# A change to a kernel

A Trainium2 kernel in raw Bass. Each change is traced through the code before it is run; then its result is given, and at the end why.

## The inputs

From the reference program:

~~~python
kernel_name = 'mk_perceiver_d1_seqx_r8_638a38'
~~~

The reference program's inputs, by name, type and shape:

~~~text
x: float32 [128, 32, 256]
ctx_1024: float32 [128, 257, 128]
L0_xattn_Wq: float32 [256, 2048]
L0_xattn_Wk: float32 [128, 2048]
L0_xattn_Wv: float32 [128, 2048]
L0_xattn_Wo: float32 [2048, 256]
L0_xattn_gq: float32 [128]
L0_xattn_gk: float32 [128]
L0_attn_mu_x: float32 [256]
L0_attn_Wx1: float32 [256, 160]
L0_attn_Wx2: float32 [5, 32, 256]
L0_attn_Wr: float32 [256, 128]
L0_attn_Ww1: float32 [256, 64]
L0_attn_Ww2: float32 [64, 128]
L0_attn_bw: float32 [128]
L0_attn_Wk: float32 [256, 128]
L0_attn_Wv: float32 [256, 256]
L0_attn_Wg: float32 [256, 256]
L0_attn_bonus: float32 [32, 4]
L0_attn_gn_w: float32 [8]
L0_attn_gn_b: float32 [8]
L0_attn_Wo: float32 [256, 256]
L0_ffn_w_gate: float32 [1024, 256]
L0_ffn_w_up: float32 [1024, 256]
L0_ffn_w_down: float32 [256, 1024]
~~~

## The kernel

This version passes the check below. Parts that the changes do not touch are left out, as marked.

~~~python
from contextlib import ExitStack
import concourse.bass as bass
from concourse import mybir
F32=mybir.dt.float32; F32R=mybir.dt.float32r; BF16=mybir.dt.bfloat16; I32=mybir.dt.int32
ACT=mybir.ActivationFunctionType; ALU=mybir.AluOpType; AX=mybir.AxisListType
P=128
MAGIC = 12582912.0
EPS = 1e-5
def new_semaphore(nc, held, name):
    held.append(nc.alloc_semaphore(name))
    return held[-1]
def ge(eng, sem, val):
    if isinstance(val, int) and val <= 0: return
    eng.wait_ge(sem, val)
# ... lines 15 to 26 left out
def norms_and_products(nc, held, x_dram, ctx_dram, wq_dram, wk_dram, wv_dram, wo_dram, gq_dram, gk_dram, rk_dram, ct_dram, xT_dram, rq_dram,
                       qk_hi, qk_lo, qk_at, vo_hi, vo_lo, ident):
    B, SKV, C = ctx_dram.shape
    SQ, DIM = x_dram.shape[1:]
    SCALE = float(P) ** -0.5
    PARTS = wq_dram.shape[1] // 512
# ... lines 33 to 36 left out
    GROUPS = B // 4
    HALF = 4 * P
    CH = N // 2
    with ExitStack() as st:
# ... lines 41 to 48 left out
        wq, wo = sb("wq_raw", [P, 2, N], F32), sb("wo_raw", [P, H, DIM], F32)
        wk, wv = sb("wk_raw", [P, N], F32), sb("wv_raw", [P, N], F32)
        wk_hi, wk_hi_at = at("kn_wk_hi", [P, N], F32R)
        wk_lo, wk_lo_at = at("kn_wk_lo", [P, N], F32R)
        rows = [sb(f"kn_rows{i}", [P, 8, C], F32) for i in range(2)]
        ct_hi = [sb(f"kn_ct_hi{i}", [P, HALF], F32R) for i in range(2)]
        ct_lo = [sb(f"kn_ct_lo{i}", [P, HALF], F32R) for i in range(2)]
        (gram_hi, gram_hi_at), (gram_lo, gram_lo_at) = at("kn_gram_hi", [P, N], F32R), at("kn_gram_lo", [P, N], F32R)
        rows_hi = sb("kn_rows_hi", [P, C], F32R)
        twice = [sb(f"kn_twice{i}", [P, C], F32) for i in range(2)]
        sqS = [sb(f"kn_sqS{i}", [P, CH], F32) for i in range(3)]
        sqG = [sb(f"kn_sqG{i}", [P, CH], F32) for i in range(2)]
        half_sq = [sb(f"kn_half{i}", [P, CH // 2], F32) for i in range(4)]
        ssq = [sb(f"kn_ssq{i}", [P, 8 * H], F32) for i in range(2)]
        ms = sb("kn_ms", [P, 8 * H], F32)
        rk = [sb(f"kn_rk{i}", [P, 8 * H], F32) for i in range(2)]
        root = sb("kn_root", [P, 8 * H], F32)
        rough = sb("kn_rough", [P, 8 * H], F32)
        step = sb("kn_step", [P, 8 * H], F32)
        eps = sb("kn_eps", [P, 1], F32)
        mark = sb("kn_mark", [1, 4], F32)
        rkT = [sb(f"kn_rkT{i}", [P, P], F32) for i in range(2)]
        turned = pb("kn_turned", [P, HALF], F32)
        keys = [pb(f"kn_keys{i}", [P, CH], F32) for i in range(3)]
        rk_turned = pb("kn_rk_turned", [P, HALF], F32)
        wk_loaded, ident_ready, eps_ready = sem("wk_loaded"), sem("ident_ready"), sem("eps_ready")
        root_ready, rough_ready, step_ready = sem("root_ready"), sem("rough_ready"), sem("step_ready")
        rows_loaded = [sem(f"rows_loaded{i}") for i in range(2)]
        w_hi_ready, w_lo_ready = sem("w_hi_ready"), sem("w_lo_ready")
        wk_turned, wkT_ready, gram_filled, gram_hi_ready, gram_lo_ready = (sem(n) for n in ("wk_turned", "wkT_ready", "gram_filled", "gram_hi_ready", "gram_lo_ready"))
        rows_hi_ready, twice_ready = sem("rows_hi_ready"), sem("twice_ready")
        ct_turned, hi_ready, lo_ready = sem("ct_turned"), sem("hi_ready"), sem("lo_ready")
        keys_ready, s_ready, g_ready = sem("keys_ready"), sem("s_ready"), sem("g_ready")
        half_ready, ssq_ready = sem("half_ready"), sem("ssq_ready")
        ms_ready, rkt_ready, rkt_copied = sem("ms_ready"), sem("rkt_ready"), sem("rkt_copied")
        rkt_stored = [sem(f"rkt_stored{i}") for i in range(2)]
        stray_stored = sem("stray_stored")
# ... lines 86 to 91 stand in the diff
        BANKS = [u % 3 for u in range(30)] + [0, 1]
        def bank(j, n):
            return keys[BANKS[8 * j + n]]
        def taken(i, j, n):
            u = 8 * j + n
            d = next(d for d in range(1, 33) if BANKS[(u - d) % 32] == BANKS[u])
            v = u - d
            kinds = [UNITS[w % 8][0] for w in range(v % 32 + 1)]
            squares = kinds[-1] == "S"
            count = (24 if squares else 8) * (i - (v < 0)) + kinds.count(kinds[-1])
            return (s_ready if squares else g_ready), count
        def sums_column(j, k, c):
            t = 4 * (k % 2) + 2 * (j % 2) + k // 2
            return t * H + c * (H // 2)
        wq_hi, wq_lo = (t[:, :, :].rearrange("p h d -> p (h d)").rearrange("p (a n) -> p a n", a=2) for t in (vo_hi, vo_lo))
        room = qk_hi[:, :, :, :].rearrange("p a h i -> p (a h i)")
        x = [over(qk_at[0] + 4 * n * DIM, f"qn_x{n}", [P, DIM])[:, :] for n in range(4)]
        xln = [over(qk_at[0] + 4 * (4 + n) * DIM, f"qn_xln{n}", [P, DIM])[:, :] for n in range(2)]
        xT_hi, xT_lo = ([room[:, (6 + 2 * k + n) * DIM:(7 + 2 * k + n) * DIM] for n in range(2)] for k in range(2))
        qsq = [over(qk_at[1] + 4 * n * 512, f"qn_qsq{n}", [P, 512])[:, :] for n in range(4)]
        mhalf = sb("qn_mhalf", [P, H], F32)
        stats, mv = [sb(f"qn_stats{n}", [P, 6], F32) for n in range(2)], [sb(f"qn_mv{n}", [P, 2], F32) for n in range(4)]
        varx, rstd, shift = ([sb(f"qn_{v}{n}", [P, 1], F32) for n in range(4)] for v in ("varx", "rstd", "shift"))
        qss, q_ms = [sb(f"qn_qss{n}", [P, H], F32) for n in range(2)], sb("qn_ms", [P, H], F32)
        rq = sqG[0][:, 0:TILES * H].rearrange("p (t h) -> p t h", h=H)
        rq_rows = sqG[1][:, 0:TILES * H].rearrange("p (t g b) -> p t g b", t=TILES, b=4)
        wqT = [over(start, f"wqT{n}", [P, N])[:, :] for n, start in enumerate((wk_hi_at, wk_lo_at))]
        wkT, wvT = (over(start, n, [P, N])[:, :].rearrange("p (h i) -> p h i", h=H) for n, start in (("wkT", gram_hi_at), ("wvT", gram_lo_at)))
        gq, gk, gain = sb("pw_gq", [P, 1], F32), sb("pw_gk", [P, 1], F32), sb("pw_gain", [P, 1], F32)
        b_col = [turned, keys[1][:, 0:512]]
        b_q = [keys[2][:, 0:512], keys[2][:, 512:CH], keys[0][:, 0:512], keys[0][:, 512:CH]]
        b_w = [keys[1][:, 512:CH], rk_turned] + b_col + b_q
        const_ready, whi_ready, wlo_ready = sem("qn_const_ready"), sem("qn_whi_ready"), sem("qn_wlo_ready")
        x_loaded = [sem(f"qn_x_loaded{n}") for n in range(4)]
        xT_stored, rq_stored = [sem(f"qn_xT_stored{n}") for n in range(2)], sem("qn_rq_stored")
        stats_ready, mv_ready, norm_ready, xln_ready = sem("qn_stats_ready"), sem("qn_mv_ready"), sem("qn_norm_ready"), sem("qn_xln_ready")
# ... lines 128 to 138 left out
        def _(sp):
# ... lines 140 to 171 left out
            sp.dma_start(wq[:, :, :], wq_dram.rearrange("(a p) n -> p a n", p=P)).then_inc(wq_loaded, 16)
# ... lines 173 to 181 left out
            with sp.Fori(1, GROUPS // 2 - 1) as i:
# ... lines 183 to 186 left out
            store_columns(GROUPS // 2 - 1, 0)
            sp.wait_ge(ct_turned, 2 * (GROUPS - 2) + 2)
            sp.wait_ge(twice_ready, 2 * (GROUPS - 2) + 2)
            sp.dma_start(rows[0][0:B, 0, :], ctx_dram[:, 2 * P, :]).then_inc(rows_loaded[0], 16)
            store_rk(GROUPS // 2 - 2, 0)
            store_columns(GROUPS // 2 - 1, 1)
            store_rk(GROUPS // 2 - 2, 1)
            for t in range(8):
                queries(t)
                if t == 1:
                    store_rk(GROUPS // 2 - 1, 0)
            store_rk(GROUPS // 2 - 1, 1)
            sp.wait_ge(step_ready, 4 * GROUPS + 4)
# ... lines 200 to 210 left out
            sp.wait_ge(wq_loaded, 16)
            for s in range(2):
                sp.wait_ge(rkt_stored[s], 16 * 2 * (GROUPS // 2))
                sp.wait_ge(ct_stored[s], 32 * (HALVES // 2))
        @block.tensor
        def _(pe):
# ... lines 217 to 226 left out
            def products(out, a, terms):
                for w, first, last in terms:
                    for n in range(CH // 512):
                        mm = pe.matmul(out[:, n * 512:(n + 1) * 512], a[w[0]], w[1][:, n * 512:(n + 1) * 512], start=first, stop=last)
# ... lines 231 to 269 left out
            def body(i, first=False):
                for j in range(4):
                    turn(4 * i + j + 1, j + 1, 64 * (i + (j + 1) // 4) + 64)if not (j == 3) else turn(4 * i + 4, 0, loads_next(i))
                    project(i, j)
                    if j == 1 and not first:
# ... lines 275 to 290 left out
            def queries(t, c):
                m = PARTS * t + c
# ... lines 293 to 303 left out
            def products_of_weights():
                for n, (kind, k) in enumerate(STEPS):
# ... lines 306 to 311 left out
                    elif n == 1:
                        pe.wait_ge(rkt_copied, GROUPS)
                    elif n >= 4:
                        pe.wait_ge(qsq_ready, PARTS * (TILES - 1) + n - 3)
# ... lines 316 to 347 left out
            with pe.Fori(1, GROUPS // 2 - 1) as i:
                body(i)
            i = GROUPS // 2 - 1
# ... lines 351 to 359 left out
            for t in range(TILES):
                pe.wait_ge(xhi_ready, t + 1)
                pe.wait_ge(xlo_ready, t + 1)
                for c in range(PARTS):
# ... lines 364 to 370 left out
        def _(act):
# ... lines 372 to 376 left out
                ge(act, keys_ready, 8 * (m - 1))
                act.activation(ct_hi[j % 2][:, :], turned[:, :], ACT.Copy).then_inc(hi_ready, 1)
            def split_rows(m, j, loads):
                s, half = (j // 2) % 2, j % 2
                if half == 0:
                    act.wait_ge(rows_loaded[s], loads)
                ge(act, twice_ready, m)
                act.activation(rows_hi[:, :], rows[s][:, 4 * half, :], ACT.Copy).then_inc(rows_hi_ready, 1)
            def squares(m, j, q):
                kind, k, c = SQUARES[q]
                n = UNITS.index(SQUARES[q])
                act.wait_ge(keys_ready, 8 * m + n + 1)
                ge(act, *((half_ready, 6 * m - 1), (half_ready, 6 * m), (ssq_ready, 8 * m), (half_ready, 6 * m + 2), (half_ready, 6 * m + 3), (ssq_ready, 8 * m + 4))[q])
                act.activation(sqS[q % 3][:, :], bank(j, n)[:, :], ACT.Square).then_inc(s_ready, 1)
            def roots(g, s, sums, width=8 * H):
                act.wait_ge(ssq_ready, sums)
                ge(act, rough_ready, g)
                act.activation(root[:, 0:width], ssq[s][:, 0:width], ACT.Sqrt, bias=eps[:, 0:1], scale=1.0 / P).then_inc(root_ready, 1)
            def copy_rkt(g, s, stored):
                act.wait_ge(rkt_ready, g + 1)
                ge(act, rkt_stored[s], stored)
                act.activation(rkT[s][:, :], rk_turned[:, 0:P], ACT.Copy).then_inc(rkt_copied, 1)
            def normalise(t):
                n = t % 2
                act.wait_ge(norm_ready, 3 * (t + 1))
                ge(act, x_turned, t - 1)
                act.activation(xln[n], x[t % 4], ACT.Identity, bias=shift[t % 4][:, 0:1], scale=rstd[t % 4][:, 0:1]).then_inc(xln_ready, 1)
            def x_hi(t):
                n = t % 2
                act.wait_ge(x_turned, t + 1)
                ge(act, q_ready, PARTS * (t - 1))
                ge(act, xT_stored[n], 32 * (t // 2))
                act.activation(xT_hi[n], b_col[n][:, 0:DIM], ACT.Copy).then_inc(xhi_ready, 1)
            def square(t, c):
                m = PARTS * t + c
                act.wait_ge(q_ready, m + 1)
# ... lines 413 to 418 stand in the diff
                for j in range(4):
                    m = 4 * i + j
                    split_hi(m + 1, i, j + 1)
                    if not isinstance(m, int) or m + 1 < HALVES:
                        split_rows(m + 1, (j + 1) % 4, 64 * (i + (j + 1) // 4) + 64)
                    squares(m, j, 0)
                    if j == 0 and not first:
                        copy_rkt(2 * i - 2, 0, 32 * i - 32)
                    if j == 2 and not first:
                        copy_rkt(2 * i - 1, 1, 32 * i - 32)
                    for q in (1, 2, 3):
                        squares(m, j, q)
                    if j == 0 and not first:
                        roots(2 * i - 1, 1, 32 * i)
                    if j == 2:
# ... lines 434 to 439 stand in the diff
            split_hi(0, 0, 0)
            split_rows(0, 0, 64)
            for c in range(2):
                act.wait_ge(gram_filled, c + 1)
# ... lines 444 to 453 stand in the diff
            x_hi(0)
            m = HALVES
            for c in range(2):
                act.wait_ge(keys_ready, 8 * m + c + 1)
                act.wait_ge(half_ready, 6 * m)
                act.activation(sqS[c][:, :], keys[c][:, :], ACT.Square).then_inc(s_ready, 1)
            copy_rkt(GROUPS - 2, 0, 32 * (GROUPS // 2 - 1))
            for t in range(TILES):
                for c in range(PARTS):
                    square(t, c)
                    if c == (0 if t else 2) and t + 1 < TILES:
                        x_hi(t + 1)
                    if c == 1 and t + 2 < TILES:
                        normalise(t + 2)
                if t == 0:
                    roots(GROUPS - 1, 1, 16 * GROUPS)
                if t == 2:
                    roots(GROUPS, 0, 16 * GROUPS + 2, H)
                if t == 4:
                    copy_rkt(GROUPS - 1, 1, 32 * (GROUPS // 2 - 1))
            for n, (kind, k) in enumerate(STEPS):
                b = b_w[n % 8]
                if kind == "k":
                    continue
                act.wait_ge(filled, n + 1)
                if kind == "q":
                    out = wqT[k // 4][:, 4 * (k % 4) * P:4 * (k % 4 + 1) * P]
                if kind == "v":
                    out = wvT[:, 4 * k:4 * k + 4, :].rearrange("p h i -> p (h i)")
                if kind == "qk":
                    if k == 0:
                        for m in range(2):
                            act.wait_ge(xT_stored[m], 16 * TILES)
                    out = qk_hi[:, k // 4, 4 * (k % 4):4 * (k % 4) + 4, :].rearrange("p h i -> p (h i)")
                if kind == "vo":
# ... lines 489 to 491 left out
        def _(dve):
# ... lines 493 to 516 left out
            def sums(m, j, n):
                kind, k, c = UNITS[n]
                if n == 0 and j % 2 == 0:
                    before = m // 2 - 1 if isinstance(m, int) else sums_g[0]
# ... lines 521 to 537 left out
            def statistics(t):
                n = t % 2
                dve.wait_ge(x_loaded[t % 4], 16 * (t // 4 + 1))
                dve.bn_stats(stats[n][:, :], x[t % 4]).then_inc(stats_ready, 1)
                dve.wait_ge(stats_ready, t + 1)
                ge(dve, norm_ready, 3 * (t - 3))
                dve.bn_aggr(mv[t % 4][:, :], stats[n][:, :]).then_inc(mv_ready, 1)
            def x_lo(t):
                n = t % 2
                dve.wait_ge(xhi_ready, t + 1)
                ge(dve, q_ready, PARTS * (t - 1))
                ge(dve, xT_stored[n], 32 * (t // 2))
                dve.tensor_tensor(xT_lo[n], b_col[n][:, 0:DIM],
                                  xT_hi[n].bitcast(F32), ALU.subtract).then_inc(xlo_ready, 1)
            def query_sums(t, c):
                m = PARTS * t + c
                if c == 0:
                    ge(dve, rq_ready, 2 * (t - 2) + 1)
                dve.wait_ge(qsq_ready, m + 1)
                dve.tensor_reduce(qss[t % 2][:, 4 * c:4 * c + 4], qsq[m % 4].rearrange("p (h d) -> p h d", d=P), AX.X, ALU.add)\
                    .then_inc(qss_ready, 1)
            def body(i, first=False):
                for j in range(4):
                    m = 4 * i + j
                    weigh(m, j, 0)
                    if not first or j:
                        for n in range(4, 8):
                            sums(m - 1, (j - 1) % 4, n)
                    if not isinstance(i, int):
                        sums_g[0] = 2 * i + j // 2 - 1
                    split_lo(m + 1, i, j + 1)
                    if not isinstance(m, int) or m + 1 < HALVES:
                        double_rows(m + 1, (j + 1) % 4)
                    weigh(m, j, 1)
                    for n in range(4):
                        sums(m, j, n)
                    if j == 0 and not first:
# ... lines 575 to 580 stand in the diff
                        query_sums(t, c)
                        if c == (0 if t else 2) and t + 1 < TILES:
                            x_lo(t + 1)
                        if c == 1 and t + 3 < TILES:
                            statistics(t + 3)
            split_lo(0, 0, 0)
            double_rows(0, 0)
            for c in range(2):
                w = slice(c * CH, (c + 1) * CH)
# ... lines 590 to 597 stand in the diff
            for n in range(4, 8):
                sums(HALVES - 1, 3, n)
                if n == 5:
                    x_lo(0)
            tiles(range(0, 1))
            for c in range(2):
                dve.wait_ge(s_ready, 6 * HALVES + c + 1)
                dve.wait_ge(ms_ready, GROUPS - 1)
                dve.wait_ge(root_ready, GROUPS - 1)
                dve.tensor_reduce(ssq[0][:, c * (H // 2):(c + 1) * (H // 2)], sqS[c][:, :].rearrange("p (h d) -> p h d", d=P), AX.X, ALU.add).then_inc(ssq_ready, 1)
            tiles(range(1, 2))
            rough_inverse(GROUPS - 1)
            tiles(range(2, 4))
            rough_inverse(GROUPS, H)
            tiles(range(4, TILES))
            dve.wait_ge(gains_loaded, 32)
            dve.scalar_tensor_tensor(out=gain[:, :], in0=gq[:, :], scalar=SCALE, in1=gk[:, :],
                                     op0=ALU.mult, op1=ALU.mult).then_inc(gain_ready, 1)
            dve.wait_ge(gain_ready, 1)
            for n, (kind, k) in enumerate(STEPS):
                b = b_w[n % 8]
                if kind == "k":
                    dve.wait_ge(filled, n + 1)
                    dve.tensor_scalar(wkT[:, 4 * k:4 * k + 4, :].rearrange("p h i -> p (h i)"), b[:, :], gain[:, 0:1],
                                      None, ALU.mult).then_inc(dve_done, 1)
                if kind == "qk":
                    dve.wait_ge(act_done, by("act", n))
                    hi, lo = (w[:, k // 4, 4 * (k % 4):4 * (k % 4) + 4, :].rearrange("p h i -> p (h i)")
                              for w in (qk_hi, qk_lo))
                    dve.tensor_tensor(lo, b[:, :], hi.bitcast(F32), ALU.subtract).then_inc(dve_done, 1)
                if kind == "vo":
                    dve.wait_ge(act_done, by("act", n))
                    hi, lo = (w[:, 2 * k:2 * k + 2, :].rearrange("p h i -> p (h i)") for w in (vo_hi, vo_lo))
                    dve.tensor_tensor(lo, b[:, :], hi.bitcast(F32), ALU.subtract).then_inc(dve_done, 1)
        @block.gpsimd
        def _(pool):
# ... lines 634 to 650 left out
                wait_apart(pool, mark[:, 2 * s:2 * s + 1], const, (ssq_ready, sums), (step_ready, 4 * g))
                pool.tensor_scalar(ms[:, 0:width], ssq[s][:, 0:width], 1.0 / P, 1e-5, ALU.mult, ALU.add).then_inc(ms_ready, 1)
                pool.wait_ge(ms_ready, g + 1)
                pool.wait_ge(rough_ready, g + 1)
                pool.tensor_tensor(step[:, 0:width], ms[:, 0:width], rough[:, 0:width], ALU.mult).then_inc(step_ready, 1)
                pool.wait_ge(step_ready, 4 * g + 1)
                pool.tensor_tensor(step[:, 0:width], step[:, 0:width], rough[:, 0:width], ALU.mult).then_inc(step_ready, 1)
                wait_apart(pool, mark[:, 2 * s + 1:2 * s + 2], const, (step_ready, 4 * g + 2))
                pool.tensor_scalar(step[:, 0:width], step[:, 0:width], -0.5, 1.5, ALU.mult, ALU.add).then_inc(step_ready, 1)
                pool.wait_ge(step_ready, 4 * g + 3)
                ge(pool, rkt_ready, g - 1)
                pool.tensor_tensor(rk[s][:, 0:width], step[:, 0:width], rough[:, 0:width], ALU.mult).then_inc(step_ready, 1)
            def inverse_std(t):
                n = t % 4
                pool.wait_ge(mv_ready, t + 1)
                ge(pool, xln_ready, t - 3)
                pool.tensor_scalar(varx[n][:, :], mv[n][:, 1:2], 1e-5, None, ALU.add).then_inc(norm_ready, 1)
                pool.wait_ge(norm_ready, 3 * t + 1)
                pool.tensor_tensor(rstd[n][:, :], varx[n][:, :], mhalf[:, 0:1], ALU.pow).then_inc(norm_ready, 1)
                pool.wait_ge(norm_ready, 3 * t + 2)
                pool.tensor_scalar(shift[n][:, :], mv[n][:, 0:1], rstd[n][:, 0:1], -1.0, ALU.mult, ALU.mult).then_inc(norm_ready, 1)
            def query_root(t):
                pool.wait_ge(qss_ready, PARTS * (t + 1))
                ge(pool, rq_ready, 2 * t)
                pool.tensor_scalar(q_ms[:, :], qss[t % 2][:, :], 1.0 / P, 1e-5, ALU.mult, ALU.add).then_inc(rq_ready, 1)
                pool.wait_ge(rq_ready, 2 * t + 1)
                pool.tensor_tensor(rq[:, t, :], q_ms[:, :], mhalf[:, :], ALU.pow).then_inc(rq_ready, 1)
            def weights_lo(c):
                r = slice(c * 512, (c + 1) * 512)
                pool.wait_ge(whi_ready, c + 1)
                pool.tensor_tensor(wq_lo[:, :, r], wq[:, :, r], wq_hi[:, :, r].bitcast(F32), ALU.subtract).then_inc(wlo_ready, 1)
            def body(i, first=False):
                for j in range(4):
                    for n in range(len(HALVED)):
                        halve(4 * i + j, j, n)
                        if n == 1 and j == 1 and not first:
# ... lines 687 to 698 stand in the diff
            for t in range(TILES):
                if t + 3 < TILES:
                    inverse_std(t + 3)
                query_root(t)
                if t == 1:
                    inverse_root(GROUPS - 1, 1, 16 * GROUPS)
                if t == 4:
                    inverse_root(GROUPS, 0, 16 * GROUPS + 2, H)
            pool.wait_ge(rq_ready, 2 * TILES)
            for b in range(4):
                for h in range(4):
                    src = rq[b * SQ:(b + 1) * SQ, :, :].rearrange("p t (g h) -> p t g h", h=4)[:, :, :, h]
                    pool.tensor_copy(rq_rows[h * SQ:(h + 1) * SQ, :, :, b], src).then_inc(rows_ready, 1)
PER = 8
def cross_attention(nc, held, x_dram, ctx_dram, qk_hi, qk_lo, vo_hi, vo_lo, rk_dram, ct_dram, xT_dram, rq_dram, vs_dram, ps_dram, x1_dram, ident):
    B, SQ, DIM = x_dram.shape
    SKV, C = ctx_dram.shape[1:]
    H = vo_hi.shape[1]
    SBS = B // PER
    TOK = PER * SQ
    QUADS = B // 4
    W = SKV + 1
    x_tok = x_dram.rearrange("b q d -> (b q) d")
    x1_tok = x1_dram.rearrange("b q d -> (b q) d")
    with ExitStack() as st:
        def sb(n, s, d): return st.enter_context(nc.sbuf_tensor("ca_" + n, s, d))
        def pb(n, s, d): return st.enter_context(nc.psum_tensor("ca_" + n, s, d))
        def sem(n): return new_semaphore(nc, held, "ca_" + n)
        stray = sb("stray", [P, C], F32)
        stray_hi, stray_lo = sb("stray_hi", [P, B], F32R), sb("stray_lo", [P, B], F32R)
        xT = [sb(f"xT{n}", [P, 2, 2, TOK], F32R) for n in range(2)]
        rq_rows = [sb(f"rq_rows{n}", [P, 2, 4, 4], F32) for n in range(2)]
        u_hi, u_lo = sb("u_hi", [P, PER, 4, 4 * SQ], F32R), sb("u_lo", [P, PER, 4, 4 * SQ], F32R)
        rows = [sb(f"rows{n}", [P, 2, C], F32) for n in range(4)]
        row_hi, row_lo = ([sb(f"row_{w}{n}", [P, 2, C], F32R) for n in range(4)] for w in ("hi", "lo"))
        rk = [sb(f"rk{n}", [P, 4, SKV], F32) for n in range(2)]
# ... lines 735 to 764 left out
        u_ready, uhi_ready, ulo_ready = sem("u_ready"), sem("uhi_ready"), sem("ulo_ready")
# ... lines 766 to 776 left out
        def live(b, n=B):
            return not isinstance(b, int) or 0 <= b < n
        def run(engine, slot):
            def body(r):
                for bb in range(2 * PER):
                    slot(2 * PER * r + bb, bb, r)
# ... lines 783 to 788 left out
        def last_values(b):
            return range(4 * b, 4 * b + 4) if isinstance(b, int) and b < 2 else ()
        def vs_free(engine, b, first):
            for n, at in enumerate(first):
                if isinstance(b, int) and b == at:
                    engine.wait_ge(vs_stored[n], 32 * (VS_SETS[n][1] - VS_SETS[n][0]))
        def pairs_ahead(b, bb):
            if isinstance(b, int) and not 0 <= b < B - PER:
                return ()
            n = bb % PER
            return (n - 1, n) if n == PER - 1 else (n - 1,) if n else ()
        def pairs_before(b, bb):
            n = b + PER - (bb % PER != 0)
            return min(n, B) if isinstance(b, int) else n
        def next_odd(bb):
            return 1 - bb // PER % 2
        def pair_bank(n):
            return b_ctx if n == PER - 1 else b_u
# ... lines 807 to 812 left out
        def u_batch(w, bb, g):
            n = bb % PER
            return w[:, 2 * g + n % 2, n // 2, :] if bb // PER % 2 else w[:, n, g, :]
        @block.sync
        def _(sp):
# ... lines 818 to 830 left out
            def load_x(i, n):
                ge(sp, u_ready, PER * (i - 1))
                sp.dma_start(xT[n][:, :, :, :].rearrange("p w a t -> p (w a t)").bitcast(F32),
                             xT_dram[bass.ds(i, 1), :, :, :, :, :].rearrange("i p w a t q -> p (i w a t q)")).then_inc(xT_loaded[n], 16)
            def load_rq(i, n):
                ge(sp, sc_used, 4 * PER * (i - 1))
# ... lines 837 to 843 left out
            def load_stray(Q, n, done):
                ge(sp, out_ready, Q - 1)
                if isinstance(Q, int) and Q == 0:
# ... lines 847 to 857 left out
            def slot(b, bb, r):
# ... lines 859 to 868 left out
                if bb % PER == 3 and live(b):
                    i = 2 * r + bb // PER
                    if live(i + 1, SBS):
                        load_rq(i + 1, 1 - bb // PER)
                    if live(i + 2, SBS):
                        load_x(i + 2, bb // PER)
# ... lines 875 to 900 left out
        def _(pe):
            def triple(out, a, w, first=True, final=True):
                (a_hi, a_lo), (w_hi, w_lo) = a, w
                pe.matmul(out, a_hi, w_hi, start=first, stop=False)
# ... lines 905 to 913 left out
            def queries_ahead(b, bb, r, n):
                odd = next_odd(bb)
                if n == 0:
                    pe.wait_ge(xT_loaded[odd], 16 * (r + bb // PER + 1))
                if n != PER - 1:
                    pe.wait_ge(ulo_ready, pairs_before(b, bb))
# ... lines 920 to 923 left out
            def scores(b, bb, g):
                n = bb % 4
                if g == 0:
                    pe.wait_ge(ct_loaded[n], 32 * ((b - n) // 4 + 1) if isinstance(b, int) else 8 * (b - n) + 32)
                    pe.wait_ge(cs_ready, 2 * b + 2)
                if bb % PER == 0:
                    pe.wait_ge(ulo_ready, b + 2 * g + 2)
                ge(pe, sc_used, 4 * b + g - 1)
                triple(b_sc[g % 2][:, 0:W], (u_batch(u_hi, bb, g), u_batch(u_lo, bb, g)), (cT_hi[n][:, :], cT_lo[n][:, :])).then_inc(sc_ready, 1)
            def turn_p(b, bb):
                pe.wait_ge(norm_ready, b + 1)
                if isinstance(b, int) and b == 0:
# ... lines 936 to 939 left out
                    for g in range(4):
                        mm = pe.transpose(b_p[k][:, g * P:(g + 1) * P], s[:, g, k * P:(k + 1) * P], ident[:, :])
                    mm.then_inc(p_turned, 1)
            def values(b, bb):
                n = bb % 4
                pe.wait_ge(split_ready, 2 * b + 2)
                ge(pe, olo_ready, b)
                for k in range(2):
                    pe.wait_ge(phi_ready, 2 * b + k + 1)
                    pe.matmul(b_val[:, :], row_hi[n][:, k, :], pT_hi[:, k, :], start=(k == 0), stop=False)
                    pe.matmul(b_val[:, :], row_lo[n][:, k, :], pT_hi[:, k, :], start=False, stop=False)
                for k in range(2):
                    pe.wait_ge(plo_ready, 2 * b + k + 1)
                    mm = pe.matmul(b_val[:, :], row_hi[n][:, k, :], pT_lo[:, k, :], start=False, stop=(k == 1))
                mm.then_inc(val_ready, 1)
            def outputs(Q, n, part, uses):
                if part == 0:
                    pe.wait_ge(olo_ready, 4 * Q + 4)
                    ge(pe, x1_ready, Q)
                for h in range(4 * part, 4 * part + 4):
                    triple(b_out[:, 0:DIM], (oT_hi[n][:, h, :], oT_lo[n][:, h, :]), (vo_hi[:, h, :], vo_lo[:, h, :]), h == 0, False)
                if part == 3:
                    pe.wait_ge(ps_loaded[n], 16 * 11 * uses)
                    pe.matmul(b_out[:, 0:DIM], ps_diag[n][:, :], vs_rows[n][:, 0, :], start=False, stop=False)
                    pe.matmul(b_out[:, 0:DIM], ps_diag[n][0:64, :], vs_rows[n][0:64, 1, :], start=False, stop=True).then_inc(out_ready, 1)
            def values_last(k):
                ge(pe, vslo_ready, k - 1)
                for v in range(2):
                    mm = triple(b_p[k % 2][:, v * DIM:(v + 1) * DIM], (stray_hi[:, :], stray_lo[:, :]), (vo_hi[:, 2 * k + v, :], vo_lo[:, 2 * k + v, :]))
                mm.then_inc(vs_ready, 1)
            def slot(b, bb, r):
                if live(b):
                    scores(b, bb, 0)
                    scores(b, bb, 1)
                for k in last_values(b)[0:2]:
# ... lines 975 to 987 stand in the diff
                    turn_last(quad(bb - 5, r), (bb - 5) // 4 % 2)
                for k in last_values(b)[2:4]:
# ... lines 990 to 997 stand in the diff
                    queries_ahead(b, bb, r, n)
            pe.wait_ge(stray_loaded, 16)
            pe.transpose(b_out[:, 0:B], stray[0:B, :], ident[0:B, 0:B]).then_inc(stray_turned, 1)
            pe.wait_ge(xT_loaded[0], 16)
            for n in range(H // 2):
                if n == 3:
                    pe.wait_ge(stray_split, 2)
                ge(pe, ulo_ready, n - 3)
                queries(b_u0[n % 4], n, xT[0], 0)
            pe.wait_ge(ulo_ready, H // 2)
            run(pe, slot)
        @block.scalar
        def _(act):
            def values_hi(k):
                act.wait_ge(vs_ready, k + 1)
                act.activation(vs_tiles[k][0], b_p[k % 2][:, :], ACT.Copy).then_inc(vshi_ready, 1)
            def queries(bank, odd, n, done):
                act.wait_ge(u_ready, done)
                act.activation(u_pair(u_hi, odd, n), bank[:, :].rearrange("p (h b q) -> p h b q", h=2, b=PER), ACT.Copy).then_inc(uhi_ready, 1)
            def slot(b, bb, r):
                for k, n in enumerate(pairs_ahead(b - 1, bb - 1)):
                    queries(pair_bank(n), next_odd(bb - 1), n, b - 1 + PER + k)
                for k in last_values(b)[0:2]:
                    values_hi(k)
                if live(b - 2):
                    ge(act, val_ready, b - 2)
                    vs_free(act, b - 2, (None, 0, None, None))
                    for k in range(2):
                        act.wait_ge(p_turned, 2 * (b - 2) + k + 1)
                        act.activation(pT_hi[:, k, :], b_p[k][:, :], ACT.Copy).then_inc(phi_ready, 1)
                for k in last_values(b)[2:4]:
                    values_hi(k)
                if bb % 4 == 1:
                    Q, n = quad(bb - 5, r), (bb - 5) // 4 % 2
                    if live(Q, QUADS):
# ... lines 1033 to 1055 left out
        def _(dve):
# ... lines 1057 to 1059 left out
            def queries(bank, odd, n, done):
                dve.wait_ge(uhi_ready, done)
                dve.tensor_tensor(u_pair(u_lo, odd, n), bank[:, :].rearrange("p (h b q) -> p h b q", h=2, b=PER), u_pair(u_hi, odd, n).bitcast(F32),
                                  ALU.subtract).then_inc(ulo_ready, 1)
            def scaled(b, bb, r, g):
                n, i = bb % 2, bb // PER % 2
# ... lines 1066 to 1068 left out
                if g == 0:
                    waits += [(rk_loaded[n], 64 * ((b - n) // 2 + 1) if isinstance(b, int) else 32 * (b - n) + 64), (p_turned, 2 * b - 6)]
                if g == 0 and bb % PER == 0:
                    waits += [(rq_loaded[i], 16 * (r + 1))]
                wait_apart(dve, cell(g + 4 * (bb % 2)), None, *waits)
                dve.tensor_tensor_reduce(sc[bb % 4][:, g, :], b_sc[g % 2][:, 0:SKV], rk[n][:, g, :],
                                         rq_rows[i][:, bb % PER // 4, g, bb % 4:bb % 4 + 1], -3.0e38, ALU.mult, ALU.max,
# ... lines 1076 to 1085 left out
            def slot(b, bb, r):
                def queries_lo():
                    for k, n in enumerate(pairs_ahead(b - 1, bb - 1)):
                        queries(pair_bank(n), next_odd(bb - 1), n, b - 1 + PER + k)
# ... lines 1090 to 1099 left out
                if bb % PER == 0:
# ... lines 1101 to 1114 left out
                if bb % PER:
# ... lines 1116 to 1144 left out
        def _(pool):
            const = ident[0:1, 1:2]
            def split_rows(b, bb):
                n = bb % 4
                wait_apart(pool, cell(8 + n), const, (rows_loaded[n], 16 * ((b - n) // 4 + 1) if isinstance(b, int) else 4 * (b - n) + 16), (val_ready, b - 3))
# ... lines 1150 to 1176 left out
def time_mixing(nc, held, x1_dram, mu_dram, wx1_dram, wx2_dram, wr_dram, ww1_dram, ww2_dram, bw_dram, wk_dram, wv_dram,
                wg_dram, bonus_dram, gw_dram, gb_dram, wo_dram, x2_dram, ff_dram, ff_cols, ff_scale):
    B, SQ, DIM = x1_dram.shape
# ... lines 1180 to 1185 left out
    T = 4
    GROUPS = SQ // T
    TOK = T * B
    ORDER = [1, 0, 2, 3, 4]
    with ExitStack() as st:
# ... lines 1191 to 1234 left out
        S = pb("S", ST * NH)
# ... lines 1236 to 1255 left out
        def live(j):
            return 0 <= j < GROUPS
        def run(step):
            for i in range(-1, GROUPS + 1):
                step(i)
        @block.sync
        def _(sp):
# ... lines 1263 to 1287 left out
            def stack(j):
                sp.wait_ge(zhi_ready, 2 * (j + 1))
                for some in (range(0, 3), range(3, NMIX)):
                    for first, parts in enumerate((z_hi, z_hi, z_lo)):
                        if first == 2:
                            sp.wait_ge(z_ready, 2 * (j + 1))
                        for q in some:
                            c = ORDER[q]
                            if first == 0:
                                ge(sp, mix_filled, NM * (j - 1) + 2 * q + 2)
                            k, r = (0, slice(RLO * c, RLO * (c + 1))) if c < 4 else (1, slice(0, RLO))
                            sp.dma_start(zs[RLO * first:RLO * (first + 1), c, :].bitcast(F32), parts[k][r, :].bitcast(F32))\
# ... lines 1300 to 1321 left out
            for n in range(2):
                sp.wait_ge(x2_stored[n], 16 * (GROUPS // 2))
        @block.tensor
        def _(pe):
# ... lines 1326 to 1423 left out
            def turn_normed(j):
# ... lines 1425 to 1427 left out
                pe.wait_ge(xT_ready, 2 * min(j + 4, GROUPS))
                pe.wait_ge(xp_ready, 2 * min(j + 4, GROUPS))
# ... lines 1430 to 1497 left out
        def _(act):
# ... lines 1499 to 1512 left out
            def normalise(j):
                n = j % 2
                act.wait_ge(norm_ready, 3 * (j + 1))
                ge(act, turned, 2 * j)
                for t in range(T):
                    s = act.activation(xn[:, t, :], xg[n][:, t, :], ACT.Identity, bias=shiftn[:, t:t + 1], scale=rstd[:, t:t + 1])
                s.then_inc(xn_ready, 1)
# ... lines 1520 to 1602 left out
            def step(i):
# ... lines 1604 to 1630 left out
                if i == -1:
                    normalise(i + 3)
                if live(i + 2):
                    low_rank(i + 2)
                if ahead and i != -1:
                    normalise(i + 3)
# ... lines 1637 to 1646 left out
            for j in range(2):
                sums(j)
                squares(j)
                normalise(j)
# ... lines 1651 to 1817 left out
        def _(pool):
# ... lines 1819 to 1828 left out
            def inverse_std(j):
                pool.wait_ge(ssq_ready, j + 1)
                pool.tensor_scalar(varx[:, :], ssq[:, :], 1.0 / DIM, 1e-5, ALU.mult, ALU.add).then_inc(norm_ready, 1)
                pool.wait_ge(norm_ready, 3 * j + 1)
                ge(pool, xn_ready, j)
                pool.tensor_tensor(rstd[:, :], varx[:, :], mhalf[:, :], ALU.pow).then_inc(norm_ready, 1)
                pool.wait_ge(norm_ready, 3 * j + 2)
                pool.tensor_tensor(shiftn[:, :], nmean[:, :], rstd[:, :], ALU.mult).then_inc(norm_ready, 1)
# ... lines 1837 to 1865 left out
            def step(i):
# ... lines 1867 to 1882 left out
                if live(i + 3):
                    inverse_std(i + 3)
# ... lines 1885 to 1900 left out
            for j in range(2):
                mean(j)
                inverse_std(j)
            run(step)
def feed_forward(nc, held, x2_dram, wgT, wuT, wdT, wscale, had_dram, out_dram):
    B, SQ, DIM = x2_dram.shape
# ... lines 1907 to 1910 left out
    with ExitStack() as st:
# ... lines 1912 to 1951 left out
        def live(t):
            return not isinstance(t, int) or 0 <= t < TILES
# ... lines 1954 to 1986 left out
        def _(pe):
            def x_columns(t, n):
                pe.wait_ge(x_loaded[n % 4], 16 * ((t - n % 4) // 4 + 1) if isinstance(t, int) else 4 * (t - n % 4) + 16)
# ... lines 1990 to 2020 left out
            def quantised_columns(t, n):
                pe.wait_ge(qa2_ready, t + 1)
                pe.wait_ge(yT_ready, 2 * t + 4 if not isinstance(t, int) or t + 1 < TILES else 2 * t + 2)
# ... lines 2024 to 2039 left out
            def down(t):
                pe.wait_ge(q2T_ready, 2 * t + 2)
                if not isinstance(t, int) or t + 5 < TILES:
# ... lines 2043 to 2115 left out
        def _(dve):
            def statistics(t, n):
                dve.wait_ge(x_loaded[n % 4], 16 * ((t - n % 4) // 4 + 1) if isinstance(t, int) else 4 * (t - n % 4) + 16)
                dve.bn_stats(stats[n % 4][:, :], x[n % 4][:, :]).then_inc(stats_ready, 1)
                wait_apart(dve, cell(n % 4), None, (stats_ready, t + 1), (rstd_ready, 2 * (t - 3)))
                dve.bn_aggr(mv[n % 4][:, :], stats[n % 4][:, :]).then_inc(mv_ready, 1)
# ... lines 2122 to 2130 left out
            def step(t, n):
# ... lines 2132 to 2149 left out
                if live(t + 2) and live(t):
                    statistics(t + 2, n + 2)
# ... lines 2152 to 2162 left out
                if live(t - 4):
# ... lines 2164 to 2166 left out
                    dve.wait_ge(xr_loaded[m], 16 * ((t - 4 - m) // 2 + 1) if isinstance(t, int) else 8 * (t - m) - 16)
                    ge(dve, stored[m], 16 * ((t - 4 - m) // 2) if isinstance(t, int) else 8 * (t - m) - 32)
# ... lines 2169 to 2173 left out
            statistics(0, 0)
# ... lines 2175 to 2181 left out
            statistics(1, 1)
            run(dve, step)
        @block.gpsimd
        def _(pool):
# ... lines 2186 to 2198 left out
            def inverse_std(t, n):
                wait_apart(pool, cell(4 + n % 4), const, (mv_ready, t + 1), (quant, QN * (t - 4) + 4))
                pool.tensor_scalar(rstd[n % 4][:, 0:1], mv[n % 4][:, 1:2], EPS, None, ALU.add).then_inc(rstd_ready, 1)
                pool.wait_ge(rstd_ready, 2 * t + 1)
                pool.tensor_tensor(rstd[n % 4][:, 1:2], rstd[n % 4][:, 0:1], mhalf[:, :], ALU.pow).then_inc(rstd_ready, 1)
            def step(t, n):
# ... lines 2205 to 2207 left out
                if live(t + 2) and live(t):
                    inverse_std(t + 2, n + 2)
            make_identity(pool, ident, id_ready)
            pool.wait_ge(const_ready, 1)
            inverse_std(0, 0)
            inverse_std(1, 1)
            run(pool, step)
def perceiver_layer(nc, x, ctx, wq, wk, wv, wo, gq, gk, mu, wx1, wx2, wr, ww1, ww2, bw, twk, twv, twg, bonus, gn_w, gn_b, two,
                    w_gate, w_up, w_down, hadamard, out):
    B, SQ, DIM = x.shape
# ... lines 2218 to 2222 left out
    xT = nc.dram_tensor("normed_columns", [B // PER, P, 2, 2, PER * SQ // P, P], F32).ap()
    rq = nc.dram_tensor("query_norms", [B // PER, P, PER * heads // 4], F32).ap()
# ... lines 2225 to 2267 left out
~~~

## The check

Each version is built for the chip and then run in the instruction-level simulator with its race detector on. The run must end, and the outputs must be finite and agree with the reference within bounds. A version can fail by a data race, a semaphore race, a deadlock, NaN or inf, wrong values, a read of memory that it has not written, or a refusal by the build. The simulator fills memory that was never written with NaN and refuses most reads of bytes that still belong to an earlier tile.

## Change 1, to the kernel above

~~~diff
--- before.py
+++ after.py
@@ -86,6 +86,7 @@
         ct_stored = [sem(f"ct_stored{i}") for i in range(2)]
         wq_loaded, wvo_loaded = sem("wq_loaded"), sem("wvo_loaded")
         HALVES = 2 * GROUPS
+        LAST = GROUPS // 2 - 1
         UNITS = [("G", 0, 0), ("S", 1, 0), ("S", 1, 1), ("S", 2, 0), ("G", 0, 1), ("S", 2, 1), ("S", 3, 0), ("S", 3, 1)]
         SQUARES = [u for u in UNITS if u[0] == "S"]
         HALVED = [UNITS[n] for n in (0, 1, 2, 4, 5, 6)]
@@ -413,6 +414,7 @@
                 ge(act, qss_ready, m - 3)
                 act.activation(qsq[m % 4], b_q[m % 4], ACT.Square).then_inc(qsq_ready, 1)
             def weights_hi(c):
+                act.wait_ge(wq_loaded, 16)
                 r = slice(c * 512, (c + 1) * 512)
                 act.activation(wq_hi[:, :, r], wq[:, :, r], ACT.Copy).then_inc(whi_ready, 1)
             def body(i, first=False):
@@ -434,6 +436,10 @@
                         roots(2 * i, 0, 32 * i + 16)
                     for q in (4, 5):
                         squares(m, j, q)
+                    if first:
+                        weights_hi(j)
+                    if isinstance(i, int) and i == LAST and j > 1:
+                        normalise(j - 2)
             for c in range(2):
                 act.wait_ge(wk_turned, c + 1)
                 act.activation(sqS[c][:, :], keys[c][:, :], ACT.Copy).then_inc(wkT_ready, 1)
@@ -444,10 +450,6 @@
                 act.activation(gram_hi[:, c * CH:(c + 1) * CH], keys[(c + 2) % 3][:, :], ACT.Copy).then_inc(gram_hi_ready, 1)
             act.wait_ge(eps_ready, 1)
             body(0, True)
-            for c in range(PARTS):
-                weights_hi(c)
-            normalise(0)
-            normalise(1)
             with act.Fori(1, GROUPS // 2 - 1) as i:
                 body(i)
             body(GROUPS // 2 - 1)
@@ -575,6 +577,8 @@
                         rough_inverse(2 * i - 1)
                     if j == 2:
                         rough_inverse(2 * i)
+                    if isinstance(i, int) and i == LAST and j < 3:
+                        statistics(j)
             def tiles(some):
                 for t in some:
                     for c in range(PARTS):
@@ -590,8 +594,6 @@
                 dve.wait_ge(gram_hi_ready, c + 1)
                 dve.tensor_tensor(gram_lo[:, w], keys[(c + 2) % 3][:, :], gram_hi[:, w].bitcast(F32), ALU.subtract).then_inc(gram_lo_ready, 1)
             body(0, True)
-            for t in range(3):
-                statistics(t)
             with dve.Fori(1, GROUPS // 2 - 1) as i:
                 body(i)
             body(GROUPS // 2 - 1)
@@ -687,12 +689,12 @@
                             inverse_root(2 * i - 1, 1, 32 * i)
                         if n == 1 and j == 3:
                             inverse_root(2 * i, 0, 32 * i + 16)
+                    if first:
+                        weights_lo(j)
+                    if isinstance(i, int) and i == LAST and j:
+                        inverse_std(j - 1)
             pool.wait_ge(const_ready, 1)
             body(0, True)
-            for t in range(3):
-                inverse_std(t)
-            for c in range(PARTS):
-                weights_lo(c)
             with pool.Fori(1, GROUPS // 2 - 1) as i:
                 body(i)
             body(GROUPS // 2 - 1)
@@ -975,13 +977,12 @@
                     values_last(k)
                 if live(b - 2):
                     turn_p(b - 2, bb - 2)
-                def last_scores():
-                    if live(b):
-                        scores(b, bb, 2)
-                        scores(b, bb, 3)
+                if live(b):
+                    scores(b, bb, 2)
+                    scores(b, bb, 3)
                 Q = quad(bb - 6, r)
-                if bb % PER:
-                    last_scores()
+                if bb % PER == 0 and live(b):
+                    ge(pe, ulo_ready, pairs_before(b, bb))
                 if bb % 4 == 2 and live(Q, QUADS):
                     pe.wait_ge(pslo_ready, Q + 1)
                 if bb % 4 == 1 and live(quad(bb - 5, r), QUADS):
@@ -990,8 +991,6 @@
                     values_last(k)
                 if live(Q, QUADS):
                     outputs(Q, (bb - 6) // 4 % 2, (bb - 6) % 4, 2 * r + (bb - 6) // 8 + 1)
-                if bb % PER == 0:
-                    last_scores()
                 if live(b - 2):
                     values(b - 2, bb - 2)
                 for n in pairs_ahead(b, bb):
~~~

### Trace

1. Hunks in order.
- Constants: `LAST = GROUPS // 2 - 1`.
- Scalar: `weights_hi` gains `act.wait_ge(wq_loaded, 16)`.
- Scalar body: `weights_hi(j)` in the first body, `normalise(j - 2)` in the last body for j = 2, 3. The loops after `body(0, True)` are removed. Touched: wq, wq_hi (over vo_hi), xln, whi_ready, xln_ready.
- Vector body: `statistics(j)` for j = 0..2 of the last body, removed from after `body(0, True)`. Touched: stats, mv, stats_ready, mv_ready.
- Pool body: `weights_lo(j)` in the first body, `inverse_std(j - 1)` for j = 1..3 of the last. Touched: wq_lo, varx, rstd, shift, wlo_ready, norm_ready.
- Tensor slot of cross attention: `scores(b, bb, 2)` and `scores(b, bb, 3)` now always follow `turn_p`; at bb % 8 == 0 a wait on ulo_ready follows them, and they no longer come after `outputs`. Banks b_sc; semaphores ulo_ready, sc_used, sc_ready.

2. Which bodies take the new branches? `body` runs with int 0, with the Fori register, and with int `GROUPS // 2 - 1`. `isinstance(i, int) and i == LAST` is therefore true once, and `first` is true once. No call is duplicated, provided the Fori range is non-empty.

3. Does j = 0..3 cover every weight part? `b_q` slices `keys[0][:, 512:CH]` as a full [P, 512] bank beside `[:, 0:512]`, so CH = 1024, N = 2048 and PARTS = 2048 // 512 = 4. Four calls give whi_ready 1..4 and wlo_ready 1..4, the removed loop's counts.

4. Is wq present when scalar reads it at j = 0? The DMA on sync increments wq_loaded by 16, and `act.wait_ge(wq_loaded, 16)` waits for all of it; the Trainium skill's DMA page says only the full 16 means all data landed. Pool reads the same wq after `pool.wait_ge(whi_ready, c + 1)`, which follows that wait. Both reads are ordered.

5. Could that wait hang? `sp.dma_start(wq...)` stands before sync's Fori. A hang needs sync to wait, before that line, for scalar work past j = 0. Lines 140 to 171 are left out, so this cannot be closed in full; nothing printed makes the load depend on scalar.

6. Is the destination free in the first body? wq_hi and wq_lo are views of vo_hi and vo_lo. The printed later writers are the "vo" steps at the end, after the query products. The overlays printed use qk_at, wk_hi_at, wk_lo_at and the gram addresses, not vo. No printed use before `body(0)` ends collides.

7. Chain of the moved statistics, run for the last body. Vector ends j = 0 with `statistics(0)`: x_loaded[0] >= 16, stats_ready 1, mv_ready 1. Pool ends j = 1 with `inverse_std(0)`: it waits mv_ready 1 and makes norm_ready 3. Scalar ends j = 2 with `normalise(0)`: it waits norm_ready 3. Then `statistics(1)`, `inverse_std(1)` and `normalise(1)` meet at mv_ready 2, norm_ready 6, xln_ready 2. `statistics(2)` at j = 2 feeds `inverse_std(2)` at j = 3, norm_ready 9. The tile loops resume with `statistics(3)`, `inverse_std(3)` and `normalise(2)`, so numbering stays continuous.

8. Can the chain form a cycle with the squares? Suppose scalar stands in `normalise(0)` at the end of j = 2. It needs pool to finish j = 1's six halvings. There are four half_sq buffers, so index 5 needs index 1 consumed; that is unit 1, taken by `sums(m, j, n)` for n < 4 in vector's same j. Vector's j = 1 needs scalar's j = 1 splits and squares, already issued. `normalise(1)` at the end of j = 3 needs pool's j = 2, which needs scalar's squares of j = 2, issued before `normalise(0)`. The waits for q = 4, 5, such as ssq_ready 8m + 4, are met by sums 0..3 of that m. The bodies of `halve`, `weigh` and `sums` are partly left out; the printed counts show no cycle.

9. Does sync need xln_ready before the tail? Its Fori lines are partly hidden. `queries(t)` runs for t in 0..7 after the last column stores, and the first four x tiles have their own buffers (`x[t % 4]`). The printed waits before it are on ct_turned and twice_ready, which do not depend on normalise. A hidden early reload of an x buffer would hang, but no line shows one.

10. Same-engine reuse: stats[0] is rewritten by `statistics(2)` after `bn_aggr(0)`; now a whole body step lies between them, including waits on pool's halvings. rstd and shift have four slots. mhalf is pool's constant, behind `pool.wait_ge(const_ready, 1)`, which still precedes `body(0, True)`. No new operand form appears; pool still touches only SBUF.

11. Cross attention at b = 8, bb = 8. `scores` g = 2 waits ulo_ready 8 + 4 + 2 = 14, g = 3 waits 16. Pairs 6 and 7 of that group are issued by tensor at the end of slot 7; scalar copies them first in slot 8 (`done` 15 and 16). What formerly sat before scores 2 and 3 and now comes after them? `outputs` part (8 - 6) % 4 = 2 only, which raises no semaphore (out_ready comes at part 3), and `turn_last` needs bb % 4 == 1. No engine can be waiting on what was moved behind. The same holds at bb = 0 of later trips.

12. Slot b = 0 differs: `last_values(0)` is 0..3, so `values_last(2)` and `values_last(3)` now follow scores 2 and 3. ulo_ready is already 8 from the prologue. Score g = 2 waits sc_used 1, g = 3 waits sc_used 2, given by vector's `scaled` g = 0, 1. A cycle needs vector to take the low part of last values 2 before `scaled` 0 or 1. That order lies in lines 1090 to 1144, mostly left out. In slot b = 1 tensor already places scores 2 and 3 before its `last_values[2:4]`; at b = 0 the question stays open but unsupported.

13. Does the earlier score overwrite b_sc? The wait `ge(pe, sc_used, 4 * b + g - 1)` frees the bank two scores back, independent of position. u reads now come earlier than before, and overwriting copies wait on u_ready from later tensor work, so their order holds. The added `ge(pe, ulo_ready, pairs_before(b, bb))` asks min(b + 8, B), already met by score 3; at b = B - 8 it is B, the total. It cannot hang.

14. Weighing: the riskiest new read is wq at j = 0, closed by `act.wait_ge(wq_loaded, 16)`; the riskiest new order is scores before last values at b = 0, resting on hidden vector lines. No printed line yields a fault. The forecast is a pass, with a deadlock as the residual risk.

Verdict before the run: it passes the check (chance of passing: 80 in 100).

### Result

The version passed the check. It also gave the right result on a Trainium2 chip.

## Why change 1 passed

A near version failed with a data race:

~~~text
RaceCondition: Single-core race (core 0)
READ(wq_raw) without proper synchronization with prior op WRITE(wq_raw) that updates wq_loaded to 16, but this READ only waited on wq_loaded >= 0. The prior op is SDMA packets on HWDGE queue of SP (qSPDynamicHW) engines 0,1,2,3,4,5,6,7,8,9,10,11,12,13,14,15 (#9 on engine 0).
Prior Instruction I-75 :  SP DMACopy out=[dt.float32@wq_raw_set:[[4096, 128], [2048, 2], [1, 2048]]] in=[dt.float32@in_L0_xattn_Wq_dram_set:[[2048, 128], [262144, 2], [1, 2048]]] queue=qSPDynamicHW mode=Copy oob_is_err=True cce_op=AluOpType.bypass single_packet=False ant_dge_precooked=True  update:S[wq_loaded]+=16
[cut]
~~~

From that version to this one:

~~~diff
--- before.py
+++ after.py
@@ -415,4 +415,5 @@
                 act.activation(qsq[m % 4], b_q[m % 4], ACT.Square).then_inc(qsq_ready, 1)
             def weights_hi(c):
+                act.wait_ge(wq_loaded, 16)
                 r = slice(c * 512, (c + 1) * 512)
                 act.activation(wq_hi[:, :, r], wq[:, :, r], ACT.Copy).then_inc(whi_ready, 1)
~~~

The easiest break was the first read of `wq_raw`. `weights_hi(j)` now runs inside `body(0, True)`, so the first split comes at the end of j = 0 instead of after all four j. The load is an SP copy that ends with `.then_inc(wq_loaded, 16)`; `act.wait_ge(wq_loaded, 16)` makes scalar hold until it lands. Pool's `weights_lo` reads the same buffer only after `pool.wait_ge(whi_ready, c + 1)`, so the one wait covers both engines.

The near version differs by that line alone. Its message reports a read of `wq_raw` that "only waited on wq_loaded >= 0" against the SP copy. The reader is cut off; it is likely the `ACT.Copy` in `weights_hi`.

The message sets the copy's update to 16 against a read that waited only for 0, and the Trainium skill's DMA page gives the rule: only the full 16 shows that the data has landed. In the kernel before the change no printed line of `weights_hi` waits on `wq_loaded`; the printed lines do not show what ordered its later reads. The near version on a chip: not run.

The trace in hindsight. The forecast was right. Step 4 decided it, by pairing the moved read with `act.wait_ge(wq_loaded, 16)` and following pool through `whi_ready`. Recounted: PARTS = 2048 // 512 = 4; `norm_ready` 3, 6, 9; `ulo_ready` 14 and 16 at b = 8, with `done` 15 and 16. One sentence of step 8 is false in part: of the waits for q = 4 and 5, only q = 5's `ssq_ready` 8m + 4 is met by sums 0..3; q = 4 waits on `half_ready` 6m + 3, which counts halvings, not sums. The forecast does not change, because those are the first three halvings of the same m, and their inputs come before q = 4. Steps 5, 8, 9 and 12 rested partly on left-out lines: sync before the wq load, the halving code, an early x reload, and vector's order at b = 0. The pass shows that none of these doubts hangs this build in the simulator, and the chip run also ended with the right result.

To carry over. When a read of a DMA-loaded buffer is moved earlier in an engine's stream, check that a wait before it still covers the load, such as one for the load's full semaphore count, and that every other reader is ordered behind the load too.
